# A change to a kernel

A Trainium2 kernel in Tile for eight cores. Each change is traced through the code before it is run; then its result is given, and at the end why.

## The inputs

From the reference program:

~~~python
kernel_name = 'mk_sandwich_d1_jaxref_r4_a9d572'
~~~

The reference program's inputs, by name, type and shape, before any split over the cores:

~~~text
L0_attn_x: bfloat16 [4, 512, 512]
L0_attn_W_xproj: bfloat16 [96, 512]
L0_attn_W_dt: bfloat16 [512, 64]
L0_attn_b_dt: bfloat16 [512]
L0_attn_A_log: bfloat16 [512, 16]
L0_attn_D_param: bfloat16 [512]
L0_ffn_router_w: bfloat16 [32, 512]
L0_ffn_e_bias: bfloat16 [32]
L0_ffn_W_gate: bfloat16 [32, 512, 256]
L0_ffn_W_up: bfloat16 [32, 512, 256]
L0_ffn_W_down: bfloat16 [32, 256, 512]
L0_ffn_shared_gate: bfloat16 [512, 512]
L0_ffn_shared_up: bfloat16 [512, 512]
L0_ffn_shared_down: bfloat16 [512, 512]
~~~

## The kernel

This version passes the check below. Lines that stand in the diff are not repeated here, as marked.

~~~python
import contextlib
import ml_dtypes
import numpy as np
from concourse import bass, mybir
from concourse.replica_groups import (
    PhysicalAddress,
    get_dma_mask_from_physical,
    logical_to_physical_core_id,
)
BF = mybir.dt.bfloat16
F32 = mybir.dt.float32
OP = mybir.AluOpType
AF = mybir.ActivationFunctionType
AX = mybir.AxisListType
ALL = ("core_a", "core_b", "hbm")
GROUPS = [list(range(8))]
CAP = 80
def input_shard_spec():
    return {
        "L0_attn_x": (("core_a", "core_b"), None, None),
        "L0_attn_W_dt": ("hbm", None),
        "L0_attn_b_dt": ("hbm",),
        "L0_attn_A_log": ("hbm", None),
        "L0_ffn_W_gate": (ALL, None, None),
        "L0_ffn_W_up": (ALL, None, None),
        "L0_ffn_W_down": (ALL, None, None),
    }
def rank_phys(arm, r):
    return logical_to_physical_core_id(arm.logical - arm.logical % 8 + r, arm.node_id_4)
def peer(arm, r):
    ph = rank_phys(arm, r)
    pa = PhysicalAddress.from_phys(ph, node_id=arm.node_id_4)
    return dict(
        pid=pa.pnc,
        routing_id=pa.rid,
        dma_engine_mask=get_dma_mask_from_physical(arm.pa.phys, ph),
    )
def engines_of(arm, src, dst):
    return bin(get_dma_mask_from_physical(rank_phys(arm, src), rank_phys(arm, dst))).count("1")
def const_bf():
    c = np.zeros((128, 704), np.float32)
    i = np.arange(128)
    c[:, 0:128] = np.eye(128)
    c[:, 128:256] = i[:, None] < i[None, :]
    c[:, 256:384] = 1.0
    c[:, 384:704] = np.repeat(np.arange(80), 4)[None, :]
    return c.astype(ml_dtypes.bfloat16)
def const_f32():
    c = np.zeros((128, 34 + 64 + 512), np.float32)
    c[:, 0] = np.arange(128)
    c[:, 1] = 1e-5
    c[:, 2:34] = -(np.arange(32) + 1) * 1e-30
    c[:, 34:98] = np.arange(64) % 16 != 0
    c[:, 98:610] = np.arange(512) % 16 != 0
    return c
def kernel(tc, ins, outs):
    nc = tc.nc
    POOL = mybir.EngineType.Pool
    x = ins["L0_attn_x"]
    out = outs[0][:].rearrange("b t d -> (b t) d")
    pid_v = nc.vector.partition_id()
    half_v = pid_v % 2
    tile_v = (pid_v // 2) * 4 + half_v
    with contextlib.ExitStack() as st:
        cp = st.enter_context(tc.sbuf_pool(name="const", bufs=1))
        wk = st.enter_context(tc.sbuf_pool(name="work", bufs=2))
        pp = st.enter_context(tc.psum_pool(name="ps", bufs=1))
        dp = st.enter_context(tc.tile_pool(name="dr", bufs=1, space=bass.MemoryType.DRAM))
        est = contextlib.ExitStack()
        ep = est.enter_context(tc.sbuf_pool(name="early", bufs=1))
        def ps(shape, dt=F32, name="g"):
# ... lines 72 to 78 stand in the diff
        cb = cp.tile([128, 704], BF, name="cb")
        cf = cp.tile([128, 610], F32, name="cf")
        wxp = ep.tile([96, 512], BF, name="wxp")
        wdt = ep.tile([128, 2, 64], BF, name="wdt")
        wdtT = ep.tile([65, 256], BF, name="wdtT")
        alog = ep.tile([128, 2, 16], BF, name="alog")
# ... lines 85 to 103 stand in the diff
        def weight_prep():
            pt = ps([128, 4, 96], BF)
            for k in range(4):
                nc.tensor.transpose(pt[:, k, :], wxp[:, k * 128 : (k + 1) * 128], ident[0:96, 0:96])
            nc.vector.tensor_copy(wxpT[:], pt[:])
            pt = ps([64, 2, 128], BF)
            for b in range(2):
                nc.tensor.transpose(pt[:, b, :], wdt[:, b, :], ident)
            nc.vector.tensor_copy(wdtT[0:64, :], pt[:].rearrange("p b d -> p (b d)"))
            nc.scalar.activation(aneg[:], alog[:], AF.Exp)
            nc.gpsimd.tensor_scalar(aneg[:], aneg[:], -1.0, None, OP.mult)
        wxpT = ep.tile([128, 4, 96], BF, name="wxpT")
        aneg = ep.tile([128, 2, 16], F32, name="aneg")
        mv = cp.tile([128, 4, 2], F32, name="mv")
        rs0 = cp.tile([128, 4], F32, name="rs0")
        ln0 = cp.tile([128, 4], F32, name="ln0")
        nm0 = cp.tile([128, 4], F32, name="nm0")
        xn = ep.tile([128, 4, 512], BF, name="xn")
        BC = [ep.tile([128, 2, 16, 256], BF, name=f"BC{s}") for s in range(2)]
# ... lines 123 to 128 stand in the diff
                nc.vector.bn_stats(bs[:], xs[:, t, :])
                nc.vector.bn_aggr(mv[:, t, :], bs[:])
            tt = slice(2 * s, 2 * s + 2)
            rstd_of(rs0[:, tt], mv[:, tt, 1], ln0[:, tt])
            nc.vector.scalar_tensor_tensor(nm0[:, tt], mv[:, tt, 0], -1.0, rs0[:, tt], OP.mult, OP.mult)
            for t in (2 * s, 2 * s + 1):
                nc.vector.tensor_scalar(xn[:, t, :], xs[:, t, :], rs0[:, t : t + 1], nm0[:, t : t + 1], OP.mult, OP.add)
            xnT = ep.tile([128, 4, 256], BF, name=f"xnT{s}")
            for kk in range(2):
                pt = ps([128, 2, 256], BF)
                for k in range(2):
                    for t in range(2):
                        nc.tensor.transpose(pt[:, k, t * 128 : (t + 1) * 128], xn[:, 2 * s + t, (2 * kk + k) * 128 : (2 * kk + k + 1) * 128], ident)
                (nc.vector.tensor_copy if kk else nc.scalar.copy)(xnT[:, 2 * kk : 2 * kk + 2, :], pt[:])
            xd = ps([96, 256])
            for k in range(4):
                nc.tensor.matmul(xd[:], wxpT[:, k, :], xnT[:, k, :], start=(k == 0), stop=(k == 3))
            bcT = ep.tile([96, 256], BF, name=f"bcT{s}")
            nc.vector.tensor_copy(bcT[64:96, :], xd[64:96, :])
            draw = ep.tile([65, 256], BF, name=f"draw{s}")
            nc.gpsimd.memset(draw[64:65, :], 1.0)
# ... lines 150 to 157 stand in the diff
                    )
# ... lines 159 to 165 stand in the diff
            nc.vector.scalar_tensor_tensor(delta[s][:], z[:], 0.0, na[:], OP.max, OP.add)
            nc.vector.tensor_tensor(u[s][:], delta[s][:], xnT[:, bass.ds(half_v * 2, 2), :], OP.mult)
        weight_prep()
        pre(0)
        pre(1)
        SY.dma_start(out=dpar[:], in_=ins["L0_attn_D_param"][:].unsqueeze(0).to_broadcast([128, 512]))
        SY.dma_start(out=rw[:], in_=ins["L0_ffn_router_w"][:, :])
        SY.dma_start(out=ebias[:], in_=ins["L0_ffn_e_bias"][:].unsqueeze(0).to_broadcast([128, 32]))
        rwT = cp.tile([128, 4, 32], BF, name="rwT")
        pt = ps([128, 4, 32], BF)
        for k in range(4):
            nc.tensor.transpose(pt[:, k, :], rw[:, k * 128 : (k + 1) * 128], ident[0:32, 0:32])
        nc.scalar.copy(rwT[:], pt[:])
        xo = cp.tile([128, 2, 512], F32, name="xo")
        yD = cp.tile([128, 2, 512], F32, name="yD")
        rso = cp.tile([128, 2], F32, name="rso")
        nmo = cp.tile([128, 2], F32, name="nmo")
        for j in range(2):
            own = bass.ds(half_v + 2 * j, 1)
            nc.vector.tensor_copy(rso[:, j : j + 1], rs0[:, own])
            nc.vector.tensor_copy(nmo[:, j : j + 1], nm0[:, own])
            nc.vector.tensor_copy(xo[:, j, :].unsqueeze(1), xs[:, own, :])
            nc.scalar.activation(yD[:, j, :], xo[:, j, :], AF.Identity, bias=nmo[:, j : j + 1], scale=rso[:, j : j + 1])
            nc.gpsimd.tensor_tensor(yD[:, j, :], yD[:, j, :], dpar[:], OP.mult)
# ... lines 190 to 214 stand in the diff
                            nc.tensor.matmul(yps[:, t, b * 128 : (b + 1) * 128], hc[:, i, t * 128 : (t + 1) * 128], ident, start=False, stop=last, skip_group_check=True)
            return yps
# ... lines 217 to 223 stand in the diff
        lT = cp.tile([128, 4, 256], BF, name="lT")
        nm1 = cp.tile([128, 2], F32, name="nm1")
        pay = cp.tile([128, 2, 64], BF, name="pay")
        wgt = cp.tile([128, 2, 32], BF, name="wgt")
        def exchange(j, yps):
            ysb = cp.tile([128, 2, 256], BF, name=f"ysb{j}")
            nc.scalar.copy(ysb[:], yps[:])
            with tc.collective(replica_groups=GROUPS, shared_outs=[yc[j][:]], sems=1, alternate_barrier_sems=True, stream="e1") as cc:
                (sm,) = cc.sems
                for arm in tc.SwitchCoreId([POOL], n=256):
                    me = arm.logical % 8
                    hf = me % 2
# ... lines 236 to 242 stand in the diff
            rs1, rs2, nm2, lt = t1x("rs1"), t1x("rs2"), t1x("nm2"), t1x("lt")
            nc.vector.tensor_tensor(yD[:, j, :], yD[:, j, :], yc[j][:].rearrange("p a d -> p (a d)"), OP.add)
            bs = wk.tile([128, 6], F32, name="bs")
            nc.vector.bn_stats(bs[:], yD[:, j, :])
            nc.vector.bn_aggr(mv1[:], bs[:])
            rstd_of(rs1[:], mv1[:, 1:2], lt[:])
            nc.vector.scalar_tensor_tensor(r1[:, j, :], yD[:, j, :], rs1[:], xo[:, j, :], OP.mult, OP.add)
            bs = wk.tile([128, 6], F32, name="bs")
            nc.vector.bn_stats(bs[:], r1[:, j, :])
# ... lines 252 to 258 stand in the diff
            nc.vector.scalar_tensor_tensor(nm1[:, j : j + 1], mv1[:, 0:1], -1.0, rs1[:], OP.mult, OP.mult)
            with tc.collective(replica_groups=GROUPS, shared_outs=[XA[j][:]], sems=1, stream="xa") as cc:
                (sm,) = cc.sems
                inc = cc.remote_dma_broadcast_einops(XA[j][:], x2h[:, j, :], remote_sem=sm, repeat="R p f -> S p R f")
                cc.wait_inc(sm, inc, acquire=[XA[j][:]])
            jt = slice(j * 128, (j + 1) * 128)
            for src, dst in ((x2h, hT), (x2l, lT)):
                pt = ps([128, 4, 128], BF)
                for k in range(4):
                    nc.tensor.transpose(pt[:, k, :], src[:, j, k * 128 : (k + 1) * 128], ident)
                nc.scalar.copy(dst[:, :, jt], pt[:])
            lg = ps([128, 32])
            for k in range(4):
                nc.tensor.matmul(lg[:], hT[:, k, jt], rwT[:, k, :], start=(k == 0), stop=False)
# ... lines 273 to 279 stand in the diff
            scg = sc[:].rearrange("p (g e) -> p g e", e=4)
            M = cp.tile([128, 8, 2], F32, name=f"M{j}")
            N = cp.tile([128, 8, 2], F32, name=f"N{j}")
            t1, t2, t3 = t1x("t1", 8), t1x("t2", 8), t1x("t3", 8)
            nc.vector.tensor_tensor(M[:], scg[:, :, 0:2], scg[:, :, 2:4], OP.max)
            nc.vector.tensor_tensor(N[:], scg[:, :, 0:2], scg[:, :, 2:4], OP.min)
            nc.vector.tensor_tensor(t1[:], M[:, :, 0], M[:, :, 1], OP.max)
            nc.vector.tensor_tensor(t2[:], M[:, :, 0], M[:, :, 1], OP.min)
            nc.vector.tensor_tensor(t3[:], N[:, :, 0], N[:, :, 1], OP.max)
            nc.vector.tensor_tensor(t2[:], t2[:], t3[:], OP.max)
            nc.vector.tensor_tensor(t1[:], t1[:], t2[:], OP.add)
            g8, e8, msk = t1x("g8", 8), t1x("e8", 8), t1x("msk", 32)
            mk, wun, wsum, big = t1x("mk", 32, BF), t1x("wun", 32), t1x("wsum"), t1x("big", 32)
            nc.vector.max(g8[:], t1[:])
            nc.vector.scalar_tensor_tensor(msk[:].rearrange("p (g e) -> p g e", e=4), t1[:].unsqueeze(2).to_broadcast([128, 8, 4]), g8[:, 2:3], scg, OP.is_ge, OP.mult)
            nc.vector.tensor_tensor(msk[:], msk[:], cf[:, 2:34], OP.add)
            nc.vector.max(e8[:], msk[:])
            nc.vector.tensor_scalar(mk[:], msk[:], e8[:, 3:4], None, OP.is_ge)
# ... lines 298 to 303 stand in the diff
            with tc.collective(replica_groups=GROUPS, shared_outs=[RA[j][:]], sems=1, stream="ra") as cc:
                (sm,) = cc.sems
                inc = cc.remote_dma_broadcast_einops(RA[j][:], pay[:, j, :], remote_sem=sm, repeat="R p f -> S p R f")
                cc.wait_inc(sm, inc, acquire=[RA[j][:]])
            nc.vector.scalar_tensor_tensor(wun[:], msk[:], e8[:, 3:4], sco[:], OP.is_ge, OP.mult, accum_out=wsum[:])
            nc.vector.tensor_scalar(wsum[:], wsum[:], 1e-20, None, OP.add)
            nc.vector.reciprocal(wsum[:], wsum[:])
            nc.vector.tensor_scalar(wgt[:, j, :], wun[:], wsum[:], 2.5, OP.mult, OP.mult)
        wg = cp.tile([128, 4, 4, 256], BF, name="wg")
        wu = cp.tile([128, 4, 4, 256], BF, name="wu")
        wd = cp.tile([128, 4, 2, 512], BF, name="wd")
        shT = [cp.tile([128, 4, 512], BF, name="sh" + nm) for nm in ("gate", "up", "down")]
        sgT, suT, sdT = shT
# ... lines 317 to 323 stand in the diff
                        for b in range(4):
                            nc.tensor.transpose(pt[:, b * 128 : (b + 1) * 128], raw[:, b, k * 128 : (k + 1) * 128], ident)
                        nc.scalar.copy(tr[:, k, :], pt[:])
                nc.sync.dma_start(out=wg[:], in_=ins["L0_ffn_W_gate"][:].rearrange("e (k p) i -> p e k i", p=128))
                nc.sync.dma_start(out=wu[:], in_=ins["L0_ffn_W_up"][:].rearrange("e (k p) i -> p e k i", p=128))
                nc.sync.dma_start(out=wd[:], in_=ins["L0_ffn_W_down"][:].rearrange("e (k p) d -> p e k d", p=128))
        yps0 = scan(0)
        exchange(0, yps0)
        front(0)
        yps1 = scan(1)
        load_ffn()
# ... lines 335 to 341 stand in the diff
            nc.vector.tensor_copy(totw[:, :, :, j, :], RA[j][:, :, bass.ds(pid_v * 4 + 32, 4)].rearrange("p (b h) e -> p e b h", h=2))
        totwf = totw[:].rearrange("p e b j h -> p (e b j h)")
        nc.vector.tensor_tensor_scan(pin[:].rearrange("p e t -> p (e t)"), cf[:, 34:98], totwf, 0.0, OP.mult, OP.add)
        nc.vector.tensor_tensor(pin[:].rearrange("p e t -> p (e t)"), pin[:].rearrange("p e t -> p (e t)"), totwf, OP.subtract)
        pg = cp.tile([128, 2, 4, 2, 4], BF, name="pg")
        S = lp.tile([128, 2, 8, CAP, 4], BF, name="S")
        pinv = pin[:].rearrange("p e (b j h) -> p j b h e", j=2, h=2)
        for j in range(2):
# ... lines 350 to 435 stand in the diff
            lt3 = cp.tile([128, 1], F32, name=f"lt3{j}")
            fin = cp.tile([128, 512], BF, name=f"fin{j}")
            bs = wk.tile([128, 6], F32, name="bs")
            nc.vector.bn_stats(bs[:], po[j][:])
            nc.vector.bn_aggr(mv3[:], bs[:])
# ... lines 441 to 461 stand in the diff
~~~

## The check

Each version is built for the chip and then run in the instruction-level simulator with its race detector on. The run must end, and the outputs must be finite and agree with the reference within bounds. A version can fail by a data race, a semaphore race, a deadlock, NaN or inf, wrong values, a read of memory that it has not written, or a refusal by the build. The simulator fills memory that was never written with NaN and refuses most reads of bytes that still belong to an earlier tile. Tile gives a tile its slot at its first write; tiles of one tag take their slots in the order in which the code first writes them, while other ready work may be reordered; a deadlock over slots is found when the kernel is built.

## Change 1, to the kernel above

~~~diff
--- before.py
+++ after.py
@@ -72,7 +72,8 @@
             return pp.tile(shape, dt, tag="g", bufs=6, name=name)
         def yb(shape, name):
             return pp.tile(shape, F32, tag="y", bufs=2, name=name)
-        nc.scalar.preload_act_table_set("natural_log_exp_and_others")
+        LNEXP, SILU = "natural_log_exp_and_others", "silu_and_others"
+        nc.scalar.preload_act_table_set(LNEXP)
         xs = ep.tile([128, 4, 512], BF, name="xs")
         cbt = nc.inline_tensor(const_bf(), name="cbt")
         cft = nc.inline_tensor(const_f32(), name="cft")
@@ -85,19 +86,21 @@
         dpar = ep.tile([128, 512], BF, name="dpar")
         rw = ep.tile([32, 512], BF, name="rw")
         ebias = cp.tile([128, 32], BF, name="ebias")
-        SY, AC = nc.sync, nc.scalar
+        SY = nc.sync
         SY.dma_start(out=xs[:, 0, :], in_=x[0, 0:128, :])
-        AC.dma_start(out=xs[:, 1, :], in_=x[0, 128:256, :])
-        SY.dma_start(out=cf[:], in_=cft[:])
-        AC.dma_start(out=cb[:], in_=cbt[:])
+        SY.dma_start(out=xs[:, 1, :], in_=x[0, 128:256, :])
         SY.dma_start(out=wxp[:], in_=ins["L0_attn_W_xproj"][:, :])
-        AC.dma_start(out=wdt[:], in_=ins["L0_attn_W_dt"][:].rearrange("(b p) r -> p b r", p=128))
+        SY.dma_start(out=cb[:], in_=cbt[:])
+        SY.dma_start(out=wdt[:], in_=ins["L0_attn_W_dt"][:].rearrange("(b p) r -> p b r", p=128))
+        SY.dma_start(out=wdtT[64:65, :], in_=ins["L0_attn_b_dt"][:].unsqueeze(0))
         SY.dma_start(out=alog[:], in_=ins["L0_attn_A_log"][:].rearrange("(b p) n -> p b n", p=128))
-        SY.dma_start(out=wdtT[64:65, :], in_=ins["L0_attn_b_dt"][:].unsqueeze(0))
         SY.dma_start(out=xs[:, 2, :], in_=x[0, 256:384, :])
         SY.dma_start(out=xs[:, 3, :], in_=x[0, 384:512, :])
+        SY.dma_start(out=cf[:], in_=cft[:])
+        epst = cp.tile([128, 1], F32, name="epst")
+        nc.vector.memset(epst[:], 1e-5)
         ident, tri, ones, iota = cb[:, 0:128], cb[:, 128:256], cb[:, 256:384], cb[:, 384:704]
-        slotp, eps = cf[:, 0:1], cf[:, 1:2]
+        slotp, eps = cf[:, 0:1], epst[:]
         def rstd_of(dst, var, tmp):
             nc.scalar.activation(tmp, var, AF.Ln, bias=eps)
             nc.scalar.activation(dst, tmp, AF.Exp, scale=-0.5)
@@ -123,6 +126,7 @@
         delta = [ep.tile([128, 2, 256], F32, name=f"delta{s}") for s in range(2)]
         u = [ep.tile([128, 2, 256], BF, name=f"u{s}") for s in range(2)]
         last_bc = [None]
+        Bfirst = []
         def pre(s):
             for t in (2 * s, 2 * s + 1):
                 bs = wk.tile([128, 6], F32, name="bs")
@@ -150,8 +154,15 @@
             nc.scalar.copy(draw[0:64, :], xd[0:64, :])
             bcd = dp.tile([32, 256], BF, name=f"bcd{s}")
             nc.sync.dma_start(out=bcd[:], in_=bcT[64:96, :])
-            for g in range(4):
-                for w in range(2):
+            if s == 0:
+                for hf in range(2):
+                    bp = ps([128, 2, 256])
+                    for i in range(2):
+                        n = 2 * hf + i
+                        nc.tensor.matmul(bp[:, i, :], ident[64:96, 64 + n : 65 + n].to_broadcast([32, 128]), bcT[64:96, :], start=True, stop=True)
+                    Bfirst.append(bp)
+            for g, w in (((1, 0), (0, 1), (2, 0), (1, 1), (3, 0), (2, 1), (3, 1), (0, 0)) if s == 0 else [(g, w) for g in range(4) for w in range(2)]):
+                if True:
                     last_bc[0] = nc.sync.dma_start(
                         out=BC[s][:, w, 4 * g : 4 * g + 4, :].rearrange("p n l -> p (n l)"),
                         in_=bcd[16 * w + 4 * g : 16 * w + 4 * g + 4, :].rearrange("n l -> (n l)").unsqueeze(0).to_broadcast([128, 1024]),
@@ -159,7 +170,7 @@
             z = ps([128, 2, 256])
             for b in range(2):
                 nc.tensor.matmul(z[:, b, :], wdtT[:, b * 128 : (b + 1) * 128], draw[:], start=True, stop=True)
-            na = ep.tile([128, 2, 256], F32, name=f"na{s}")
+            na = ep.tile([128, 2, 256], F32, name="na")
             nc.scalar.activation(na[:], z[:], AF.Abs)
             nc.scalar.activation(na[:], na[:], AF.Exp, scale=-1.0)
             nc.scalar.activation(na[:], na[:], AF.Ln, bias=1.0)
@@ -190,25 +201,45 @@
         zero = cp.tile([128, 512], BF, name="zero")
         nc.gpsimd.memset(zero[:], 0.0)
         carry = ep.tile([128, 2, 16, 1], BF, name="carry")
+        NDA = 3
+        dAt = [ep.tile([128, 4, 256], F32, name=f"dA{i}") for i in range(NDA)]
+        for t_ in dAt:
+            nc.gpsimd.memset(t_[:, :, 0:1], 0.0)
+        dA0 = ep.tile([128, 2, 16], F32, name="dA0")
+        cnt = [0]
+        ON_POOL = {(0, 0, 3), (0, 1, 1), (0, 1, 3), (1, 0, 1), (1, 0, 3), (1, 1, 1)}
         def scan(s):
             yps = yb([128, 2, 256], f"yps{s}")
             nc.tensor.matmul(yps[:].rearrange("p a d -> p (a d)"), zero[:, 0:128], zero[:], start=True, stop=False, skip_group_check=True)
+            if s == 1:
+                for b in range(2):
+                    nc.gpsimd.tensor_scalar(dA0[:, b, :], aneg[:, b, :], delta[1][:, b, 0:1], None, OP.mult)
+                nc.scalar.activation(dA0[:], dA0[:], AF.Exp)
+                nc.gpsimd.tensor_tensor(dA0[:], dA0[:], carry[:].rearrange("p b n o -> p b (n o)"), OP.mult)
             for b in range(2):
                 for g in range(4):
+                    gs = slice(4 * g, 4 * g + 4)
                     dbx = ep.tile([128, 4, 256], BF, name="dbx", bufs=3)
-                    eng = nc.gpsimd if (g == 3 and b == 1) else nc.vector
-                    eng.tensor_tensor(dbx[:], u[s][:, b : b + 1, :].to_broadcast([128, 4, 256]), BC[s][:, 0, 4 * g : 4 * g + 4, :], OP.mult)
-                    h = ep.tile([128, 4, 256], BF, name="hh", bufs=4)
+                    if (s, b, g) == (0, 0, 0):
+                        for hf in range(2):
+                            nc.vector.tensor_tensor(dbx[:, 2 * hf : 2 * hf + 2, :], u[s][:, b : b + 1, :].to_broadcast([128, 2, 256]), Bfirst[hf][:], OP.mult)
+                    else:
+                        eng = nc.gpsimd if (s, b, g) in ON_POOL else nc.vector
+                        eng.tensor_tensor(dbx[:], u[s][:, b : b + 1, :].to_broadcast([128, 4, 256]), BC[s][:, 0, gs, :], OP.mult)
+                    dA = dAt[cnt[0] % NDA]
+                    cnt[0] += 1
                     for i in range(4):
                         n = 4 * g + i
-                        dA = ep.tile([128, 256], F32, name="dA", bufs=8)
-                        nc.scalar.activation(dA[:], delta[s][:, b, :], AF.Exp, scale=aneg[:, b, n : n + 1])
-                        init = 0.0 if s == 0 else carry[:, b, n, :]
-                        nc.vector.tensor_tensor_scan(h[:, i, :], dA[:], dbx[:, i, :], init, OP.mult, OP.add)
+                        nc.scalar.activation(dA[:, i, 1:256], delta[s][:, b, 1:256], AF.Exp, scale=aneg[:, b, n : n + 1])
+                    if s == 1:
+                        nc.gpsimd.tensor_tensor(dbx[:, :, 0:1], dbx[:, :, 0:1], dA0[:, b, gs].unsqueeze(2), OP.add)
+                    h = ep.tile([128, 4, 256], BF, name="hh", bufs=4)
+                    nc.vector.tensor_tensor_scan(h[:].rearrange("p n l -> p (n l)"), dA[:].rearrange("p n l -> p (n l)"), dbx[:].rearrange("p n l -> p (n l)"), 0.0, OP.mult, OP.add)
                     if s == 0:
-                        nc.gpsimd.tensor_copy(carry[:, b, 4 * g : 4 * g + 4, :], h[:, :, 255:256])
+                        nc.gpsimd.tensor_copy(carry[:, b, gs, :], h[:, :, 255:256])
                     hc = ep.tile([128, 4, 256], BF, name="hc", bufs=3)
-                    nc.gpsimd.tensor_tensor(hc[:], h[:], BC[s][:, 1, 4 * g : 4 * g + 4, :], OP.mult)
+                    eng = nc.vector if (s, b, g) == (1, 1, 3) else nc.gpsimd
+                    eng.tensor_tensor(hc[:], h[:], BC[s][:, 1, gs, :], OP.mult)
                     for i in range(4):
                         last = b == 1 and g == 3 and i == 3
                         for t in range(2):
@@ -217,7 +248,7 @@
         yc = [cp.tile([128, 2, 256], BF, name=f"yc{j}") for j in range(2)]
         XA = [cp.tile([128, 8, 512], BF, name=f"XA{j}") for j in range(2)]
         RA = [cp.tile([128, 8, 64], BF, name=f"RA{j}") for j in range(2)]
-        r1 = cp.tile([128, 2, 512], F32, name="r1")
+        r1 = yD
         x2h = cp.tile([128, 2, 512], BF, name="x2h")
         x2l = cp.tile([128, 2, 512], BF, name="x2l")
         hT = cp.tile([128, 4, 256], BF, name="hT")
@@ -236,7 +267,7 @@
                     cc.remote_dma(yc[j][:, hf, :], ysb[:, 1 - hf, :], remote_sem=sm, **peer(arm, me ^ 1))
                     cc.remote_dma(yc[j][:, hf, :], ysb[:, hf, :], remote_sem=sm, **peer(arm, me))
                     cc.wait_inc(sm, engines_of(arm, me, me) + engines_of(arm, me ^ 1, me), acquire=[yc[j][:]])
-        def front(j):
+        def front(j, after_logits=None, after_pos=None):
             def t1x(name, w=1, dt=F32):
                 return cp.tile([128, w], dt, name=f"{name}{j}")
             mv1, mv2 = t1x("mv1", 2), t1x("mv2", 2)
@@ -252,7 +283,7 @@
             nc.vector.bn_aggr(mv2[:], bs[:])
             rstd_of(rs2[:], mv2[:, 1:2], lt[:])
             nc.vector.scalar_tensor_tensor(nm2[:], mv2[:, 0:1], -1.0, rs2[:], OP.mult, OP.mult)
-            x2f = wk.tile([128, 512], F32, name="x2f")
+            x2f = wk.tile([128, 512], F32, tag="f512", bufs=1, name="x2f")
             nc.vector.tensor_scalar(x2h[:, j, :], r1[:, j, :], rs2[:], nm2[:], OP.mult, OP.add)
             nc.scalar.activation(x2f[:], r1[:, j, :], AF.Identity, bias=nm2[:], scale=rs2[:])
             nc.vector.tensor_tensor(x2l[:, j, :], x2f[:], x2h[:, j, :], OP.subtract)
@@ -273,7 +304,9 @@
             for k in range(4):
                 nc.tensor.matmul(lg[:], lT[:, k, jt], rwT[:, k, :], start=False, stop=(k == 3))
             sco, sc = t1x("sco", 32), t1x("sc", 32)
-            nc.scalar.activation(sco[:], lg[:], AF.Exp, scale=-1.0)
+            sco_i = nc.scalar.activation(sco[:], lg[:], AF.Exp, scale=-1.0)
+            if after_logits is not None:
+                after_logits(sco_i)
             nc.vector.tensor_scalar(sco[:], sco[:], 1.0, None, OP.add)
             nc.vector.reciprocal(sco[:], sco[:])
             nc.vector.tensor_tensor(sc[:], sco[:], ebias[:], OP.add)
@@ -298,6 +331,8 @@
             pos = ps([128, 2, 32])
             nc.tensor.matmul(pos[:, 0, :], tri, mk[:], start=True, stop=True)
             nc.tensor.matmul(pos[:, 1, :], ones, mk[:], start=True, stop=True)
+            if after_pos is not None:
+                after_pos()
             nc.vector.tensor_scalar(big[:], mk[:], -1000.0, 1000.0, OP.mult, OP.add)
             nc.vector.tensor_tensor(pay[:, j, 0:32], pos[:, 0, :], big[:], OP.add)
             nc.vector.tensor_copy(pay[:, j, 32:64], pos[:, 1, :])
@@ -317,7 +352,7 @@
         def load_ffn():
             with tc.issue_after(last_bc[0].ins):
                 for tr, nm in zip(shT, ("gate", "up", "down")):
-                    raw = wk.tile([128, 4, 512], BF, name="shraw", bufs=1)
+                    raw = wk.tile([128, 4, 512], BF, name="shraw", bufs=3)
                     nc.sync.dma_start(out=raw[:], in_=ins["L0_ffn_shared_" + nm][:].rearrange("(b p) d -> p b d", p=128))
                     for k in range(4):
                         pt = ps([128, 512], BF)
@@ -335,7 +370,26 @@
         exchange(1, yps1)
         est.close()
         lp = st.enter_context(tc.sbuf_pool(name="late", bufs=1))
-        front(1)
+        HsT = lp.tile([128, 4, 256], BF, name="HsT")
+        def shared(ib):
+            gu = ps([128, 2, 256])
+            for w, sT in enumerate((sgT, suT)):
+                for k in range(4):
+                    nc.tensor.matmul(gu[:, w, :], sT[:, k, ib * 128 : (ib + 1) * 128], hT[:, k, :], start=(k == 0), stop=(k == 3))
+            sg = wk.tile([128, 256], F32, name="sg")
+            nc.scalar.activation(sg[:], gu[:, 0, :], AF.Silu)
+            nc.vector.tensor_tensor(HsT[:, ib, :], sg[:], gu[:, 1, :], OP.mult)
+        def after_logits(ins_):
+            with tc.issue_after(ins_.ins):
+                nc.scalar.preload_act_table_set(SILU)
+            shared(0)
+            shared(1)
+        def after_pos():
+            shared(2)
+            shared(3)
+        PE = mybir.EngineType.PE
+        late = st.enter_context(tc.manual_schedule(engines={PE}))
+        front(1, after_logits, after_pos)
         totw = cp.tile([128, 4, 4, 2, 2], F32, name="totw")
         pin = cp.tile([128, 4, 16], F32, name="pin")
         for j in range(2):
@@ -350,86 +404,95 @@
             nc.vector.tensor_tensor(pg[:, j], RA[j][:, :, bass.ds(pid_v * 4, 4)].rearrange("p (b h) e -> p b h e", h=2), pinv[:, j], OP.add)
         for j in range(2):
             for q in range(4):
-                nc.vector.tensor_tensor(
+                s_ins = nc.vector.tensor_tensor(
                     S[:, j, 2 * q : 2 * q + 2],
                     pg[:, j, q].unsqueeze(2).to_broadcast([128, 2, CAP, 4]),
                     iota.rearrange("p (s e) -> p s e", e=4).unsqueeze(1).to_broadcast([128, 2, CAP, 4]),
                     OP.is_equal,
                 )
-        XT = lp.tile([128, 4, 4, CAP], BF, name="XT")
-        for k in range(4):
-            xp = ps([128, CAP, 4])
-            for t in range(16):
-                j, r = t // 8, t % 8
-                nc.tensor.matmul(xp[:], XA[j][:, r, k * 128 : (k + 1) * 128], S[:, j, r], start=(t == 0), stop=(t == 15))
-            (nc.vector.tensor_copy if k % 2 else nc.scalar.copy)(XT[:, k, :, :], xp[:].rearrange("p s e -> p e s"))
-        tota = cp.tile([128, 32, 4, 2, 2], F32, name="tota")
-        pall = cp.tile([128, 32, 16], F32, name="pall")
+                if j == 0 and q == 3:
+                    mid_s = s_ins
+        tota = lp.tile([128, 32, 4, 2, 2], F32, name="tota")
+        pall = lp.tile([128, 32, 16], F32, name="pall")
         for j in range(2):
             nc.scalar.copy(tota[:, :, :, j, :], RA[j][:, :, 32:64].rearrange("p (b h) e -> p e b h", h=2))
         totaf = tota[:].rearrange("p e b j h -> p (e b j h)")
-        nc.vector.tensor_tensor_scan(pall[:].rearrange("p e t -> p (e t)"), cf[:, 98:610], totaf, 0.0, OP.mult, OP.add)
-        ST, WB = [], []
-        for j in range(2):
-            off = cp.tile([128, 32], F32, name=f"off{j}")
-            tv = bass.ds(tile_v + 2 * j, 1)
-            nc.vector.tensor_tensor(off[:].unsqueeze(2), pall[:, :, tv], tota[:].rearrange("p e b j h -> p e (b j h)")[:, :, tv], OP.subtract)
-            pw = cp.tile([128, 64], BF, name=f"pw{j}")
-            nc.vector.tensor_tensor(pw[:, 0:32], pay[:, j, 0:32], off[:], OP.add)
-            nc.vector.tensor_copy(pw[:, 32:64], wgt[:, j, :])
-            pt = ps([64, 128], BF)
-            nc.tensor.transpose(pt[:], pw[:], ident)
-            pwT = cp.tile([64, 128], BF, name=f"pwT{j}")
-            nc.vector.tensor_copy(pwT[:], pt[:])
-            pwd = dp.tile([64, 128], BF, name=f"pwd{j}")
-            nc.sync.dma_start(out=pwd[:], in_=pwT[:])
+        ST = []
+        pwd = dp.tile([64, 256], BF, name="pwd")
+        pwT = lp.tile([64, 256], BF, name="pwT")
+        with tc.issue_after(mid_s.ins):
+            nc.vector.tensor_tensor_scan(pall[:].rearrange("p e t -> p (e t)"), cf[:, 98:610], totaf, 0.0, OP.mult, OP.add)
+            pws = []
+            for j in range(2):
+                off = cp.tile([128, 32], F32, name=f"off{j}")
+                tv = bass.ds(tile_v + 2 * j, 1)
+                nc.vector.tensor_tensor(off[:].unsqueeze(2), pall[:, :, tv], tota[:].rearrange("p e b j h -> p e (b j h)")[:, :, tv], OP.subtract)
+                pw = cp.tile([128, 64], BF, name=f"pw{j}")
+                nc.vector.tensor_tensor(pw[:, 0:32], pay[:, j, 0:32], off[:], OP.add)
+                nc.gpsimd.tensor_copy(pw[:, 32:64], wgt[:, j, :])
+                pws.append(pw)
+        XT = lp.tile([128, 4, 4, CAP], BF, name="XT")
+        xps = [ps([128, CAP, 4]) for _ in range(4)]
+        def disp(t):
+            j, r = t // 8, t % 8
+            for k in range(4):
+                nc.tensor.matmul(xps[k][:], XA[j][:, r, k * 128 : (k + 1) * 128], S[:, j, r], start=(t == 0), stop=(t == 15))
+        for t in range(10):
+            disp(t)
+        pt = ps([64, 2, 128], BF)
+        for j in range(2):
+            nc.tensor.transpose(pt[:, j, :], pws[j][:], ident)
+        for t in range(10, 16):
+            disp(t)
+        nc.scalar.copy(pwT[:], pt[:].rearrange("p j t -> p (j t)"))
+        nc.sync.dma_start(out=pwd[:], in_=pwT[:])
+        for j in range(2):
             S_ = lp.tile([CAP, 32, 128], BF, name=f"ST{j}")
             W_ = lp.tile([CAP, 32, 128], BF, name=f"WB{j}")
-            nc.sync.dma_start(out=S_[:].rearrange("p e t -> p (e t)"), in_=pwd[0:32, :].rearrange("e t -> (e t)").unsqueeze(0).to_broadcast([CAP, 4096]))
-            nc.sync.dma_start(out=W_[:].rearrange("p e t -> p (e t)"), in_=pwd[32:64, :].rearrange("e t -> (e t)").unsqueeze(0).to_broadcast([CAP, 4096]))
-            nc.vector.tensor_scalar(S_[:], S_[:], slotp[0:CAP, :], None, OP.is_equal)
-            nc.vector.tensor_tensor(S_[:], S_[:], W_[:], OP.mult)
-            ST.append(S_)
+            nc.sync.dma_start(out=S_[:], in_=pwd[0:32, j * 128 : (j + 1) * 128].unsqueeze(0).to_broadcast([CAP, 32, 128]))
+            nc.sync.dma_start(out=W_[:], in_=pwd[32:64, j * 128 : (j + 1) * 128].unsqueeze(0).to_broadcast([CAP, 32, 128]))
+            ST.append((S_, W_))
+        for k in range(4):
+            (nc.vector.tensor_copy if k % 2 else nc.scalar.copy)(XT[:, k, :, :], xps[k][:].rearrange("p s e -> p e s"))
+        po = [yb([128, 512], f"po{j}") for j in range(2)]
+        for j in range(2):
+            for ib in range(4):
+                nc.tensor.matmul(po[j][:], HsT[:, ib, j * 128 : (j + 1) * 128], sdT[:, ib, :], start=(ib == 0), stop=False)
         Yall = lp.tile([CAP, 8, 4, 512], BF, name="Yall")
-        Ye = [cp.tile([CAP, 512], BF, name=f"Ye{e}") for e in range(4)]
-        nc.scalar.preload_act_table_set("silu_and_others")
+        Ye = [lp.tile([CAP, 512], BF, name=f"Ye{e}") for e in range(4)]
+        Hes = []
+        for e in range(4):
+            gu = ps([128, 4, CAP])
+            for w, ww in enumerate((wg, wu)):
+                for ib in range(2):
+                    for k in range(4):
+                        nc.tensor.matmul(gu[:, 2 * w + ib, :], ww[:, e, k, ib * 128 : (ib + 1) * 128], XT[:, k, e, :], start=(k == 0), stop=(k == 3))
+            sg = wk.tile([128, 2, CAP], F32, name="sge")
+            silu_i = nc.scalar.activation(sg[:], gu[:, 0:2, :], AF.Silu)
+            He = wk.tile([128, 2, CAP], BF, name="He", bufs=4)
+            nc.vector.tensor_tensor(He[:], sg[:], gu[:, 2:4, :], OP.mult)
+            Hes.append(He)
+        with tc.issue_after(silu_i.ins):
+            nc.scalar.preload_act_table_set(LNEXP)
         with tc.collective(replica_groups=GROUPS, shared_outs=[Yall[:]], sems=4, stream="ya") as cc:
             for e in range(4):
-                gu = ps([128, 4, CAP])
-                for w, ww in enumerate((wg, wu)):
-                    for ib in range(2):
-                        for k in range(4):
-                            nc.tensor.matmul(gu[:, 2 * w + ib, :], ww[:, e, k, ib * 128 : (ib + 1) * 128], XT[:, k, e, :], start=(k == 0), stop=(k == 3))
-                sg = wk.tile([128, 2, CAP], F32, name="sge")
-                nc.scalar.activation(sg[:], gu[:, 0:2, :], AF.Silu)
-                He = wk.tile([128, 2, CAP], BF, name="He", bufs=4)
-                nc.vector.tensor_tensor(He[:], sg[:], gu[:, 2:4, :], OP.mult)
                 yp = ps([CAP, 512])
                 for ib in range(2):
-                    nc.tensor.matmul(yp[:], He[:, ib, :], wd[:, e, ib, :], start=(ib == 0), stop=(ib == 1))
+                    nc.tensor.matmul(yp[:], Hes[e][:, ib, :], wd[:, e, ib, :], start=(ib == 0), stop=(ib == 1))
                 nc.scalar.copy(Ye[e][:, 0:256], yp[:, 0:256])
                 nc.vector.tensor_copy(Ye[e][:, 256:512], yp[:, 256:512])
                 inc = cc.remote_dma_broadcast_einops(Yall[:, :, e, :], Ye[e][:], remote_sem=cc.sems[e], repeat="R p f -> S p R f")
                 cc.wait_inc(cc.sems[e], inc, acquire=[Yall[:, :, e, :]])
-        HsT = cp.tile([128, 4, 256], BF, name="HsT")
-        for ib in range(4):
-            gu = ps([128, 2, 256])
-            for w, sT in enumerate((sgT, suT)):
-                for k in range(4):
-                    nc.tensor.matmul(gu[:, w, :], sT[:, k, ib * 128 : (ib + 1) * 128], hT[:, k, :], start=(k == 0), stop=(k == 3))
-            sg = wk.tile([128, 256], F32, name="sg")
-            nc.scalar.activation(sg[:], gu[:, 0, :], AF.Silu)
-            nc.vector.tensor_tensor(HsT[:, ib, :], sg[:], gu[:, 1, :], OP.mult)
-        po = [yb([128, 512], f"po{j}") for j in range(2)]
-        for j in range(2):
-            for ib in range(4):
-                nc.tensor.matmul(po[j][:], HsT[:, ib, j * 128 : (j + 1) * 128], sdT[:, ib, :], start=(ib == 0), stop=False)
-        nc.scalar.preload_act_table_set("natural_log_exp_and_others")
+        for j in range(2):
+            S_, W_ = ST[j]
+            nc.vector.tensor_scalar(S_[:], S_[:], slotp[0:CAP, :], None, OP.is_equal)
+            for q in range(2):
+                nc.vector.tensor_tensor(S_[:, 16 * q : 16 * q + 16], S_[:, 16 * q : 16 * q + 16], W_[:, 16 * q : 16 * q + 16], OP.mult)
         ov = out.rearrange("(b j h p) d -> p j b h d", p=128, j=2, h=2)
         for j in range(2):
             for e in range(4):
                 for r in range(8):
-                    nc.tensor.matmul(po[j][:], ST[j][:, r * 4 + e, :], Yall[:, r, e, :], start=False, stop=(e == 3 and r == 7))
+                    nc.tensor.matmul(po[j][:], ST[j][0][:, r * 4 + e, :], Yall[:, r, e, :], start=False, stop=(e == 3 and r == 7))
             mv3 = cp.tile([128, 2], F32, name=f"mv3{j}")
             rs3 = cp.tile([128, 1], F32, name=f"rs3{j}")
             nm3 = cp.tile([128, 1], F32, name=f"nm3{j}")
@@ -441,21 +504,22 @@
             rstd_of(rs3[:], mv3[:, 1:2], lt3[:])
             nc.vector.scalar_tensor_tensor(nm3[:], mv3[:, 0:1], -1.0, rs3[:], OP.mult, OP.mult)
             nc.vector.tensor_tensor(nm3[:], nm3[:], nm1[:, j : j + 1], OP.add)
-            ff = wk.tile([128, 512], F32, name="ff")
+            ff = wk.tile([128, 512], F32, tag="f512", bufs=1, name="ff")
             for q in range(2):
                 qs = slice(q * 256, (q + 1) * 256)
                 nc.scalar.activation(ff[:, qs], po[j][:, qs], AF.Identity, bias=nm3[:], scale=rs3[:])
                 nc.vector.tensor_tensor(fin[:, qs], ff[:, qs], r1[:, j, qs], OP.add)
-            with tc.collective(replica_groups=GROUPS, shared_outs=[XA[j][:]], sems=1, alternate_barrier_sems=True, stream=f"gt{j}") as cc:
-                (sm,) = cc.sems
+            with tc.collective(replica_groups=GROUPS, shared_outs=[XA[j][:]], sems=2, alternate_barrier_sems=True, stream=f"gt{j}") as cc:
                 for arm in tc.SwitchCoreId([POOL], n=256):
                     me = arm.logical % 8
                     if me == 0:
                         cc.wait_entry_barrier(synchronizes=[XA[j][:]])
-                        cc.wait_inc(sm, sum(engines_of(arm, r, 0) for r in range(1, 8)), acquire=[XA[j][:]])
+                        cc.wait_inc(cc.sems[0], sum(engines_of(arm, r, 0) for r in range(1, 4)), acquire=[XA[j][:, 1:4, :]])
+                        cc.wait_inc(cc.sems[1], sum(engines_of(arm, r, 0) for r in range(4, 8)), acquire=[XA[j][:, 4:8, :]])
                     else:
-                        cc.remote_dma(XA[j][:, me, :], fin[:], remote_sem=sm, **peer(arm, 0))
+                        cc.remote_dma(XA[j][:, me, :], fin[:], remote_sem=cc.sems[me // 4], **peer(arm, 0))
             nc.sync.dma_start(out=ov[:, j, 0, 0], in_=fin[:])
-            ob = XA[j][:].rearrange("p (b h) d -> p h b d", h=2)
-            nc.sync.dma_start(out=ov[:, j, :, 1], in_=ob[:, 1])
-            nc.scalar.dma_start(out=ov[:, j, 1:4, 0], in_=ob[:, 0, 1:4])
+            nc.sync.dma_start(out=ov[:, j, 0, 1], in_=XA[j][:, 1, :])
+            nc.scalar.dma_start(out=ov[:, j, 1], in_=XA[j][:, 2:4, :])
+            nc.sync.dma_start(out=ov[:, j, 2], in_=XA[j][:, 4:6, :])
+            nc.scalar.dma_start(out=ov[:, j, 3], in_=XA[j][:, 6:8, :])
~~~

### Trace

**Step 1. The hunks, in order.**
- Names for table sets; all loads go to `SY`, `AC` is gone; `eps` becomes `epst`, set by a memset.
- `pre(0)` builds `Bfirst`: two PSUM tiles of tag "g" (6 slots). The BC load order changes; `na` becomes one tag with one slot.
- `scan`: three lasting `dAt` tiles, one scan over 1024 columns per group, `dA0` for the carry, more work on Pool.
- `r1 = yD`; `x2f` and `ff` share tag "f512" with one slot; `shraw` gets 3 slots.
- `front` gets callbacks; `shared` moves into `front(1)`; PE runs under `manual_schedule`.
- `tota`, `pall`, `HsT`, `Ye`, `pwT` sit in `late`; dispatch interleaves four banks; one `pwd` [64, 256].
- The "ya" collective keeps only the down matmuls; "gt" uses two semaphores.

**Step 2. Does any name lose its writer?** `AC` was used only in the load lines that the hunk rewrites. `slotp` still reads `cf`, loaded by `SY.dma_start(out=cf[:], in_=cft[:])`. `epst` is written by `nc.vector.memset(epst[:], 1e-5)` before `rstd_of` is first called. All `ident` reads follow the `cb` load, and Tile adds the waits.

**Step 3. Is `Bfirst` the right data and legal?** The stationary operand is `ident[64:96, 64 + n : 65 + n].to_broadcast([32, 128])`: for n = 0, row 64 is 1 and the other 31 are 0, so every output partition receives `bcT[64, :]`. For n = 3 it is row 67. The DMA path for g = 0, w = 0 delivers `bcd` rows 0 to 3, which are the same rows. Both operands start at partition 64 with K = 32. The column step 0 lies within the range that the Trainium skill's TensorE page allows even for fast weight load. The tile has 2 × 256 fp32 = 2 KiB, one bank. The second `start=True` clears bits, not data, and nothing accumulates afterwards. The reader is `nc.vector.tensor_tensor` with one PSUM input; (0, 0, 0) is not in `ON_POOL`, so Pool never touches PSUM.

**Step 4. Can the two held slots lock up?** Tag "g" has 6. While both `bp` tiles live, `z` of `pre(0)` and the tiles of `pre(1)` use the other four, each freed by a copy or, for `z`, by the `scalar_tensor_tensor` that writes `delta[s]`. Even if a later tile had to take a `bp` slot, the reader needs only `u[0]`, which depends on `z` of `pre(0)` and not on `pre(1)`. No cycle forms.

**Step 5. Does the flattened scan reset at each n?** `nc.gpsimd.memset(t_[:, :, 0:1], 0.0)` zeroes column 0 of all four segments, and activations write only `dA[:, i, 1:256]`. At flat positions 0, 256, 512 and 768 the state is 0 × previous + dbx. For s = 0 that equals a start from 0. For s = 1, dbx column 0 first gains `dA0[:, b, gs]`, which is exp(aneg·delta[1][0])·carry, the missing term. Group counts run 0..15 over 3 tiles: trip 3 reuses tile 0 after trip 0's scan, a tracked write-after-read; trip 15 uses tile 0 too. Column 0 is never overwritten. `carry` is fully written by s = 0's eight copies before `dA0` reads it. The extra bf16 rounding touches one column of values that `h` rounds to bf16 anyway.

**Step 6. Pool operands.** `aneg`, `delta`, `dA0`, `dbx`, `carry` and `hc` are all in SBUF. Pool reading what Pool wrote stays within the same partitions, and Tile adds waits in any case.

**Step 7. Does `r1 = yD` destroy a needed value?** The line `scalar_tensor_tensor(r1[:, j, :], yD[:, j, :], rs1[:], xo[:, j, :], ...)` becomes in place over an identical pattern. The statistics of `yD` are taken before it. Afterwards only `r1` is wanted, and j selects separate slices. Nothing is lost.

**Step 8. Space.** Growth: `shraw` +8 KiB, `dAt` +4. Reductions: `r1` −4, `x2f`/`ff` −6, `na` −2, and about 10 KiB leave `const` for `late`, which shares room with `early`. Roughly: `early` 91, `const` 85, `work` 19, together near 195 KiB against about 208. That is no close call.

**Step 9. PE in code order: can it wait on itself?** The order in `front(1)` is transposes, `lg`, `shared(0)`, `shared(1)`, `pos`, `shared(2)`, `shared(3)`, then dispatch. `shared` reads both halves of `hT`: half 0 comes from `front(0)`, half 1 from the copy before `lg`. `sgT` and `suT` come from `load_ffn`, earlier in the code. Slots: `gu` of shared 2 and 3 plus four `xps` make 6. The tile for `pws` then needs `gu` of shared 2 freed, which takes a Silu and a multiply that need no later PE work. `pws` needs RA, `tota` and `mid_s`, none of them later on PE. The `gu` of expert 0 needs `XT`, copied after t = 15. Four expert `gu` tiles plus `yp` fit, and each `gu` is freed by its `He`. `He` has 4 slots for 4 held tiles. `po` takes the "y" slots that the `ysb` copies released. PE never waits on work queued behind it.

**Step 10. Accumulation groups.** The `xps` groups are open together, but each is in its own bank, with start at t = 0 and stop at t = 15; the t split 0–9 and 10–15 covers all 16. `po[j]` opens with ib = 0, stays open, and the last matmul has e = 3, r = 7. No other tile shares those banks, so no `start` clears their bits.

**Step 11. Combine layout.** `pt` [64, 2, 128] becomes `pwT` [64, 256] with column j·128 + t. The loads take `pwd[0:32, j * 128 : (j + 1) * 128]` and rows 32:64, broadcast to [80, 32, 128]. The destination shape agrees. `S_` is then compared with `slotp` and multiplied in two halves, 0:16 and 16:32, covering all 32 before the final matmuls.

**Step 12. Activation tables.** Preloading SILU is ordered after `sco_i` of `front(1)`; all Ln and Exp of the scans and fronts feed that point or precede it in the code. The last preload follows the fourth expert's Silu; the tail's Ln needs the final `po`. The ScalarE page says the back end places a load before every activation that needs one, so an odd order would cost time.

**Step 13. The "gt" semaphores.** Senders use `cc.sems[me // 4]`: 1, 2, 3 give 0 and 4..7 give 1. Core 0 waits sums over `range(1, 4)` and `range(4, 8)`; each wait needs every increment of its semaphore, so no subset meets it. Acquired slices 1:4 and 4:8 cover the reads 1, 2:4, 4:6 and 6:8. Rank r = 2b + h, and `ov[:, j, 1]` takes ranks 2 and 3: correct.

**Step 14. `late` over `early`.** `HsT` is written early, in `front(1)`, in room that `early` held. No `early` tile is read after `est.close()`: `scan(1)` and the `yD` setup come before it, and slot release is tracked. Peers write `Yall` only inside its collective.

**Step 15. Weighing.** No step ended in a fault. The riskiest new access is the scan's read of column 0 of the lasting `dA` tiles, closed by the memset over `dAt` and the 1:256 writes; next is PE's fixed order, closed by the slot count. What remains is the builder's unseen treatment of `manual_schedule` and of the step-0 weights. The forecast is a pass.

Verdict before the run: it passes the check (chance of passing: 83 in 100).

### Result

The version deadlocked.

~~~text
concourse.bass_interp.DeadlockException: Deadlock detected!
Tile dA0_303 (needed by I-1350, InstTensorScalarPtr from kernel.py::216) is waiting for a slot of tag 'dA0' (without tag= or offset=, a tile's tag is its name) of pool 'early' (bufs=1); all of that tag's slots are held by dA0_297.
Tile dbx_1411 (needed by I-1412, InstTensorTensor from kernel.py::228) is waiting for a slot of tag 'dbx' (without tag= or offset=, a tile's tag is its name) of pool 'early' (bufs=3); all of that tag's slots are held by dbx_1354, dbx_1373, dbx_1392.
If the tiles on a line above must be live at the same time, raise bufs= for their tag or give some of them another tag.
Core 0, ins I-1352, InstActivation from kernel.py::217 deadlocked waiting for instruction I-1350, InstTensorScalarPtr from kernel.py::216 to complete in instruction I-1352
Core 0, ins I-1352, InstActivation from kernel.py::217 deadlocked waiting for instruction I-1351, InstTensorScalarPtr from kernel.py::216 to complete in instruction I-1352
Core 0, ins I-1353, InstTensorTensor from kernel.py::218 deadlocked waiting for instruction I-1351, InstTensorScalarPtr from kernel.py::216 to complete in instruction I-1353
Core 0, ins I-1353, InstTensorTensor from kernel.py::218 deadlocked waiting for instruction I-1352, InstActivation from kernel.py::217 to complete in instruction I-1353
Core 0, ins I-1353, InstTensorTensor from kernel.py::218 deadlocked waiting for instruction I-1350, InstTensorScalarPtr from kernel.py::216 to complete in instruction I-1353
Core 0, ins I-1360, InstTensorTensor from kernel.py::235 deadlocked waiting for instruction I-1353, InstTensorTensor from kernel.py::218 to complete in instruction I-1360
Core 0, ins I-1360, InstTensorTensor from kernel.py::235 deadlocked waiting for instruction I-1350, InstTensorScalarPtr from kernel.py::216 to complete in instruction I-1360
[cut]
~~~

## Trying a fix

`dAt = [ep.tile([128, 4, 256], F32, name=f"dA{i}") for i in range(NDA)]` names its first tile `dA0`. The separate carry tile is also named `dA0`. An untagged tile takes its name as tag, so both share one slot of pool `early` (bufs=1). The message shows dA0_303, the carry tile, waiting for dA0_297, which is `dAt[0]`. That tile stays live until the scan of trip 15, in `scan(1)`. Every group there first adds `dA0[:, b, gs]` into `dbx`, so the release needs the waiting tile: a cycle. I-1352, I-1353 and I-1360 follow from I-1350. The three held `dbx` tiles, and dbx_1411 behind them, are its consequence. The message is cut afterwards. The two kinds of tile must live together, so they need different tags or a higher `bufs=` for their tag; renaming the list gives the first without an extra slot of 4 KiB.

~~~diff
--- before.py
+++ after.py
@@ -203,5 +203,5 @@
         carry = ep.tile([128, 2, 16, 1], BF, name="carry")
         NDA = 3
-        dAt = [ep.tile([128, 4, 256], F32, name=f"dA{i}") for i in range(NDA)]
+        dAt = [ep.tile([128, 4, 256], F32, name=f"dAt{i}") for i in range(NDA)]
         for t_ in dAt:
             nc.gpsimd.memset(t_[:, :, 0:1], 0.0)
~~~

The names `dAt0`, `dAt1` and `dAt2` no longer meet `dA0`, so the carry product gets its own slot and each `dbx` can be freed after its scan. The cost is 128 bytes per partition in `early`, small beside the space estimated as free. No other printed name of a pool collides this way. The remaining risk is a fault that this deadlock hid, in the fixed PE order or the overlap of `late` with `early`; both looked sound. Chance of passing: 85 in 100.

The patched version passed the check.

The pass confirms that the shared tag was the fault, and the detector found nothing behind it; the patched version was not run on a chip. The patch cures the fault and gives up no overlap and no part of the change. Renaming `dA0` at its own line would do as well. The try's "carry tile" means `dA0`, not the tile named `carry`.

## Why change 1 failed

The rule that decides the case is printed in the message: a tile that has neither `tag=` nor `offset=` takes its name as its tag, and tiles of one tag share the slots of that tag. Two different Python variables do not separate them. Before the change the decay tiles were all `name="dA"` with `bufs=8`, each was read by one scan and then free, and no other printed tile bore that name. The change made them lasting tiles with numbered names, and put beside them a tile whose name is one of those names.

On a chip. The build stops while the instructions are being ordered, so no program exists and nothing reaches a chip.

The trace in hindsight. Step 5 stopped short. It followed `dAt` and `dA0` as Python variables and noted, correctly for the data, "`carry` is fully written by s = 0's eight copies before `dA0` reads it", without asking which slot each tile occupies. It even noted that trip 15 uses tile 0, the fact that keeps the slot held during `scan(1)`.

Step 2 looked only for missing writers, not for a repeated name. Step 4 checked slots for tag "g" and step 9 for PE's tiles; the names in `early` were not expanded and compared. Step 8 summed bytes, which cannot reveal a shared tag. Step 15 therefore took the `dA` tiles as "closed by the memset", and put the remaining risk in `manual_schedule` and the step-0 weights. The patched version keeps both and passes. "No step ended in a fault" reported only what the steps had asked, and the forecast of a pass was wrong.

To carry over. When a change adds tiles without `tag=` or `offset=`, expand every formatted name and compare it with the other tags in that pool; tiles of one tag share its `bufs` slots, and if more of them than that must be live together the build deadlocks.
